# A change to a kernel

A Trainium2 kernel in raw Bass. Each change is traced through the code before it is run; then its result is given, and at the end why.

## The inputs

From the reference program:

~~~python
kernel_name = 'mk_metaformer_d2_conv_nhwc128_r4_13f1d5'
~~~

The reference program's inputs, by name, type and shape:

~~~text
x: float32 [1, 128, 128, 32]
L0_conv_mask: float32 [1, 128, 128]
L0_conv_ln1_w: float32 [32]
L0_conv_ln1_b: float32 [32]
L0_conv_pi_w: float32 [32, 32]
L0_conv_pi_b: float32 [32]
L0_conv_gi_w: float32 [32, 32]
L0_conv_gi_b: float32 [32]
L0_conv_ln2_w: float32 [16]
L0_conv_ln2_b: float32 [16]
L0_conv_po_w: float32 [16, 32]
L0_conv_po_b: float32 [32]
L0_conv_go_w: float32 [16, 32]
L0_conv_go_b: float32 [32]
L0_ffn_W: float32 [32, 32]
L0_ffn_V: float32 [32, 32]
L0_ffn_gamma: float32 [32]
L0_ffn_beta: float32 [32]
L1_conv_mask: float32 [1, 128, 128]
L1_conv_ln_in_w: float32 [32]
L1_conv_ln_in_b: float32 [32]
L1_conv_w_ap: float32 [32, 32]
L1_conv_b_ap: float32 [32]
L1_conv_w_ag: float32 [32, 32]
L1_conv_b_ag: float32 [32]
L1_conv_w_bp: float32 [32, 32]
L1_conv_b_bp: float32 [32]
L1_conv_w_bg: float32 [32, 32]
L1_conv_b_bg: float32 [32]
L1_conv_ln_out_w: float32 [32]
L1_conv_ln_out_b: float32 [32]
L1_conv_w_z: float32 [32, 32]
L1_conv_b_z: float32 [32]
L1_conv_w_g: float32 [32, 32]
L1_conv_b_g: float32 [32]
L1_ffn_router_w: float32 [32, 8]
L1_ffn_router_b: float32 [8]
L1_ffn_expert_w: float32 [8, 32, 32]
L1_ffn_expert_b: float32 [8, 32]
~~~

## The kernel

This version passes the check below. Parts that the changes do not touch are left out, as marked.

~~~python
from contextlib import ExitStack
import concourse.bass as bass
from concourse import mybir
ALU = mybir.AluOpType
ACT = mybir.ActivationFunctionType
AX = mybir.AxisListType
F32 = mybir.dt.float32
BF16 = mybir.dt.bfloat16
I32 = mybir.dt.int32
P = 128
C = 32
D2 = C // 2
S = P // C
TILES = P // S
HALF = P // 2
GROUP = 4
GROUPS = TILES // GROUP
BANK = 512
EXPERTS = 8
CHUNK = 16
NCHUNKS = P * P // CHUNK
FIRST = 4
SWEPT = CHUNK - FIRST
EPS_LN = 1e-5
EPS_C = 1e-6
STEPS = 16
POOL_SLOTS = 1
SAME = 2.0 ** -22
ROOT = float(0x5F3759DF)
CUBIC = 0.375
RAW = {"A": (0, 64), "C": (64, 192), "G": (192, 224), "Z": (224, 256), "R": (256, 264),
       "E": (264, 520), "W": (520, 552), "V": (552, 584), "gamma": (584, 585), "beta": (585, 586)}
NRAW = 586
RAW_O = (520, 584)
NROW = 584
LN_OF = {"A": 0, "C": 1, "G": 1, "Z": 2, "R": None, "E": None}
def build(nc, a, out):
    ctx = ExitStack()
    with ctx:
        def sb(name, shape, dt=F32):
            return ctx.enter_context(nc.sbuf_tensor(name, shape, dt))
        def sem(name):
            return ctx.enter_context(nc.semaphore(name))
# ... lines 44 to 49 left out
        xn = sb("xn", [P, 2, GROUP, P])
# ... lines 51 to 53 left out
        mask_c = sb("mask_c", [P, P])
        sums = sb("sums", [P, P])
        var = sb("var", [P, P])
        sd = sb("sd", [P, P])
        rstd = sb("rstd", [P, P])
# ... lines 59 to 118 left out
        ps = ctx.enter_context(nc.psum_tensor("ps", [P, 8 * BANK], F32))
        def bank(b, n=1):
            return ps[:, b * BANK:(b + n) * BANK]
# ... lines 122 to 154 left out
        f_prod = sem("f_prod")
        f_kept = sem("f_kept")
        s_step = [sem(f"s_step{st}") for st in range(2)]
        s_state = [sem(f"s_state{st}") for st in range(2)]
        r_step = [sem(f"r_step{st}") for st in range(2)]
        r_state = [sem(f"r_state{st}") for st in range(2)]
        ends_kept = sem("ends_kept")
        ends_again = sem("ends_again")
        flag_turned = sem("flag_turned")
        flag_set = sem("flag_set")
        y_turn = sem("y_turn")
        y_added = sem("y_added")
        d_logits = sem("d_logits")
        chosen = sem("chosen")
        d_exp = sem("d_exp")
        y_again = sem("y_again")
        halves = sem("halves")
        gate_ready = sem("gate_ready")
        gate_kept = sem("gate_kept")
        bn_act = sem("bn_act")
        bn_done = sem("bn_done")
        bn_var = sem("bn_var")
        block = ctx.enter_context(nc.Block())
        steps = [0]
        def chain(eng, ins):
            steps[0] += 1
            ins.then_inc(dve_step, 1)
            eng.wait_ge(dve_step, steps[0])
        class Norm:
            def __init__(self, name, chans, scale, eps):
                self.chans, self.scale, self.eps = chans, scale, eps
                self.squared = sem(name + "_squared")
                self.done = sem(name + "_done")
        QUARTERS = 4
        QT = P // QUARTERS
        def bcast(v, n):
            return v.unsqueeze(2).to_broadcast([P, v.shape[1], n])
        PIECES = ((0, 32), (32, 64), (64, 128))
        LAST = len(PIECES) - 1
        WHOLE = -1
        def piece(t, p):
            lo, hi = (0, P) if p == WHOLE else PIECES[p]
            return t[:, lo:hi]
        def quarter(t, q):
            return t[:, q * QT:(q + 1) * QT]
        def quarter_of(t, q, chans):
            return t[:, 0:P * chans].rearrange("p (j c) -> p j c", c=chans)[:, q * QT:(q + 1) * QT, :]
        def take_sum(dve, nm, src, q, ready):
            ready(q)
            dve.tensor_reduce(quarter(sums, q), quarter(src, q), AX.X, ALU.add)
        def take_square(act, nm, src, q, ready):
            ready(q)
            act.activation(quarter_of(squares, q, nm.chans), quarter(src, q), ACT.Square).then_inc(nm.squared, 1)
        def take_squares(dve, nm, q):
            dve.wait_ge(nm.squared, q + 1)
            return dve.tensor_reduce(quarter(var, q), quarter_of(squares, q, nm.chans), AX.X, ALU.add)
        def take_var(dve, nm, p):
            n = nm.chans
            chain(dve, dve.scalar_tensor_tensor(piece(newton, p), piece(sums, p), -nm.scale / (n * n), piece(sums, p),
                                                ALU.mult, ALU.mult))
            chain(dve, dve.scalar_tensor_tensor(piece(newton, p), piece(var, p), nm.scale / n, piece(newton, p),
                                                ALU.mult, ALU.add))
            chain(dve, dve.tensor_scalar(piece(sd, p), piece(newton, p), 0.0, nm.eps, ALU.max, ALU.add))
            take_rstd(dve, nm, p)
        def take_rstd(dve, nm, p):
            v, y, t = piece(sd, p), piece(rstd, p), piece(newton, p)
            chain(dve, dve.tensor_scalar(y.bitcast(I32), v.bitcast(I32), -0.5, ROOT, ALU.mult, ALU.add))
            chain(dve, dve.tensor_tensor(t, y, y, ALU.mult))
            chain(dve, dve.tensor_tensor(t, t, v, ALU.mult))
            chain(dve, dve.scalar_tensor_tensor(t, t, -10.0 / 3, t, ALU.add, ALU.mult))
            chain(dve, dve.scalar_tensor_tensor(y, t, 5.0, y, ALU.add, ALU.mult))
            chain(dve, dve.tensor_tensor(t, y, y, ALU.mult))
            chain(dve, dve.scalar_tensor_tensor(t, t, -0.5 * CUBIC ** 3, v, ALU.mult, ALU.mult))
            dve.scalar_tensor_tensor(y, t, 1.5 * CUBIC, y, ALU.add, ALU.mult).then_inc(nm.done, 1)
        def fused_dve(dve, nm, src, ready, scale, gate, meanwhile=None, late=None, after={}):
            def reduce(q):
                take_sum(dve, nm, src, q, ready)
                chain(dve, take_squares(dve, nm, q))
            reduce(0)
            if meanwhile:
                meanwhile()
            take_var(dve, nm, 0)
            dve.wait_ge(nm.done, 1)
            scale(0, 0, True)
            scale(1, 1, True)
            reduce(1)
            take_var(dve, nm, 1)
            dve.wait_ge(nm.done, 2)
            scale(2, 0, False)
            gate(0, 0, True)
            scale(3, 1, False)
            reduce(2)
            gate(1, 1, True)
            reduce(3)
            take_var(dve, nm, 2)
            dve.wait_ge(nm.done, 3)
            if after:
                for g in range(4, GROUPS + 2):
                    if g < GROUPS:
                        scale(g, g % 2, False)
                    gate(g - 2, g % 2, False)
                    if g - 2 in after:
                        after[g - 2]()
                return
            with dve.Fori(2, GROUPS // 2) as it:
                for b in range(2):
                    scale(2 * it + b, b, False)
                    gate(2 * it + b - 2, b, False)
            if late:
                late()
            gate(GROUPS - 2, 0, False)
            gate(GROUPS - 1, 1, False)
        def fused_pool(pool, nm, work):
            with pool.Fori(0, GROUPS // 2) as it:
                work(2 * it, 0, False)
                work(2 * it + 1, 1, False)
        def fused_act(act, nm, src, ready, copy, gate, after={}):
            take_square(act, nm, src, 0, ready)
            take_square(act, nm, src, 1, ready)
            copy(0, 0, True)
            take_square(act, nm, src, 2, ready)
            copy(1, 1, True)
            gate(0, 0, True)
            take_square(act, nm, src, 3, ready)
            copy(2, 0, False)
            gate(1, 1, True)
            copy(3, 1, False)
            gate(2, 0, False)
            for g in range(4, GROUPS):
                copy(g, g % 2, False)
                if g in after:
                    after[g]()
                gate(g - 1, (g - 1) % 2, False)
            gate(GROUPS - 1, 1, False)
        both = dict(scale=1.0 + EPS_LN, eps=EPS_LN * EPS_C)
# ... lines 290 to 292 left out
        n_c = Norm("nc", C, **both)
        n_z = Norm("nz", C, 1.0, EPS_LN)
        n_d = Norm("nd", C, 1.0, EPS_LN)
        def x_q(q):
            return x[:, q * QT:(q + 1) * QT, :]
        x_flat = x[:, :, :].rearrange("p j c -> p (j c)")
        prod_t = prod[:, :].rearrange("p (j c) -> p j c", c=C)
        pair_t = prod[:, 0:P * D2].rearrange("p (j c) -> p j c", c=D2)
        class Proj:
            def __init__(self, name):
                self.scaled = sem(name + "_scaled")
                self.turned = sem(name + "_turned")
                self.copied = sem(name + "_copied")
                self.projected = sem(name + "_projected")
                self.gates = sem(name + "_gates")
                self.masked = sem(name + "_masked")
                self.used = sem(name + "_used")
                self.added = sem(name + "_added")
        p_a, p_o, p_b, p_c, p_z, p_d = (Proj(n) for n in ("pa", "po", "pb", "pc", "pz", "pd"))
        def groups(eng, head, tail, last=True):
            head(0, 0, True)
            head(1, 1, True)
            tail(0, 0, True)
            with eng.Fori(1, GROUPS // 2) as it:
                head(2 * it, 0, False)
                tail(2 * it - 1, 1, False)
                head(2 * it + 1, 1, False)
                tail(2 * it, 0, False)
            tail(GROUPS - 1, 1, False)
        def groups_straight(eng, head, tail):
            for g in range(GROUPS):
                head(g, g % 2, g < 2)
                if g:
                    tail(g - 1, (g - 1) % 2, g - 1 < 2)
            tail(GROUPS - 1, 1, False)
        def groups_ahead(eng, head, tail):
            head(0, 0, True)
            head(1, 1, True)
# ... lines 331 to 340 left out
        def nothing(g, s, early):
            pass
        def scale_group(dve, pj, width, of):
            ntok = 16
            def f(g, s, early):
                if not early:
                    dve.wait_ge(pj.turned, g - 1)
                src = of[:, 0:P * width].rearrange("p (g t c) -> p g t c", t=ntok, c=width)
                r = rstd[:, :].rearrange("p (g t) -> p g t", t=ntok)
                dst = xn[:, s, :, :].rearrange("p a b -> p (a b)")[:, 0:ntok * width]
                rg = r[:, bass.ds(g, 1), :].rearrange("p a t -> p (a t)")
                dve.tensor_tensor(dst.rearrange("p (t c) -> p t c", c=width),
                                  src[:, bass.ds(g, 1), :, :].rearrange("p a t c -> p (a t) c"),
                                  bcast(rg, width), ALU.mult).then_inc(pj.scaled, 1)
            return f
        def turn_group(pe, pj, tiles=GROUP):
            def f(g, s, early):
                pe.wait_ge(pj.scaled, g + 1)
                if not early:
                    pe.wait_ge(pj.copied, g - 1)
                for t in range(tiles):
                    ins = pe.transpose(bank(s)[:, t * P:(t + 1) * P], xn[:, s, t, :], ident[:, :])
                ins.then_inc(pj.turned, 1)
            return f
        def copy_group(act, pj, tiles=GROUP):
            def f(g, s, early):
                act.wait_ge(pj.turned, g + 1)
                if not early:
                    act.wait_ge(pj.projected, g - 1)
                act.activation(xt[:, s, 0:tiles, :].rearrange("p a b -> p (a b)"),
                               bank(s)[:, 0:tiles * P], ACT.Copy).then_inc(pj.copied, 1)
            return f
        def row(v):
            return v.rearrange("(a n) -> a n", a=1)
        def col(v):
            return v.rearrange("(n a) -> n a", a=1)
        def weights_a():
            return [(lnv[:, 0:1], col(a["L0_conv_ln1_w"])),
                    (raw[0:C, 0:C], a["L0_conv_pi_w"]),
                    (raw[0:C, C:2 * C], a["L0_conv_gi_w"]),
                    (lnv[:, 1:2], col(a["L0_conv_ln1_b"])),
                    (raw[C:C + 1, 0:C], row(a["L0_conv_pi_b"])),
                    (raw[C:C + 1, C:2 * C], row(a["L0_conv_gi_b"]))]
# ... lines 384 to 407 left out
        def _(sp):
            def load_x(q):
                sp.dma_start(x_q(q), a["x"][0, :, q * QT:(q + 1) * QT, :]).then_inc(ld_x[q], 16)
            load_x(0)
            load_x(1)
            for dst, src in weights_a()[3:]:
                sp.dma_start(dst, src).then_inc(ld_a, 16)
            load_x(2)
            load_x(3)
            sp.dma_start(mask_a[:, :], a["L0_conv_mask"][0]).then_inc(ld_m, 16)
            for dst, src in weights():
                sp.dma_start(dst, src).then_inc(ld_w, 16)
            sp.dma_start(mask_c[:, :], a["L1_conv_mask"][0]).then_inc(ld_mc, 16)
            for g in range(GROUPS):
                sp.wait_ge(p_d.added, 4 * (g + 1))
                sp.dma_start(out[0, :, 16 * g:16 * g + 16, :], x[:, 16 * g:16 * g + 16, :]).then_inc(stored, 16)
            sp.wait_ge(stored, 16 * GROUPS)
        def split_rows(eng, chained, lo, hi):
            c = slice(lo, hi)
            chained(eng, eng.tensor_copy(b_hi[:, c], b_full[:, c]))
            chained(eng, eng.tensor_tensor(b_rest[:, c], b_full[:, c], b_hi[:, c], ALU.subtract))
            chained(eng, eng.tensor_copy(b_mid[:, c], b_rest[:, c]))
            chained(eng, eng.tensor_tensor(b_rest2[:, c], b_rest[:, c], b_mid[:, c], ALU.subtract))
            chained(eng, eng.tensor_scalar(rows[:, c], b_hi[:, c], third[:, 0:1], None, ALU.mult))
            chained(eng, eng.tensor_scalar(b_mid[:, c], b_mid[:, c], third[:, 1:2], None, ALU.mult))
            chained(eng, eng.tensor_scalar(b_rest2[:, c], b_rest2[:, c], third[:, 2:3], None, ALU.mult))
            chained(eng, eng.tensor_tensor(rows[:, c], rows[:, c], b_mid[:, c], ALU.add))
            chained(eng, eng.tensor_tensor(rows[:, c], rows[:, c], b_rest2[:, c], ALU.add))
        def block_diag(eng, dst, src, blk, nb, cols):
            return eng.tensor_tensor(dst, src.unsqueeze(1).to_broadcast([P, nb, cols]),
                                     blk[:, :].unsqueeze(2).to_broadcast([P, nb, cols]), ALU.mult)
        @block.gpsimd
        def _(pool):
            psteps = [0]
            def then(eng, ins):
                psteps[0] += 1
                ins.then_inc(pool_step, 1)
                eng.wait_ge(pool_step, psteps[0])
            def select(t, w, op, fill, base, mult, pattern):
                v = t[:, :].rearrange("p (a b) -> p a b", b=w) if w else t[:, :]
                return pool.affine_select(out=v, in_=v, compare_op=op, fill=fill, base=base,
                                          pattern=pattern, channel_multiplier=mult)
            pool.memset(blk4[:, :], 1.0)
            pool.memset(blk8[:, :], 1.0)
# ... lines 452 to 465 left out
            for e in range(EXPERTS):
                pool.memset(rank[:, e:e + 1], float(EXPERTS - e))
            def mask_gated(pj, msk, chans, per):
                def f(g, s, early):
                    n = 16 // per
                    if msk is mask_a:
                        pool.wait_ge(ld_m, 16)
                    for h in range(per):
                        pool.wait_ge(pj.used, per * g + h + 1)
                        m = msk[:, :].rearrange("p (g k) -> p g k", k=n)[:, bass.ds(per * g + h, 1), :]
                        v = gated[:, 0:chans, :].rearrange("p o (g k) -> p g o k", k=n)
                        v = v[:, bass.ds(per * g + h, 1), :, :].rearrange("p a o k -> p (a o) k")
                        pool.tensor_tensor(v, v, m.to_broadcast([P, chans, n]), ALU.mult).then_inc(pj.masked, 1)
                return f
# ... lines 480 to 487 left out
            def add_out(pj):
                def f(g, s, early):
                    pool.wait_ge(pj.used, g + 1)
                    v = x[:, :, :].rearrange("p (g t) c -> p g (t c)", t=16)[:, bass.ds(g, 1), :]
                    v = v.rearrange("p a n -> p (a n)")
                    pool.tensor_tensor(v, v, sg[:, s, :], ALU.add).then_inc(pj.added, 1)
                return f
            def mask_and_add(g, s, early):
                pool.wait_ge(p_o.used, g + 1)
                m = mask_a[:, :].rearrange("p (g t) -> p g t", t=16)[:, bass.ds(g, 1), :]
                v = sg[:, s, :].rearrange("p (t o) -> p t o", o=C)
                pool.tensor_tensor(v, v, bcast(m.rearrange("p a t -> p (a t)"), C),
                                   ALU.mult).then_inc(p_o.masked, 1)
                pool.wait_ge(p_o.masked, g + 1)
                add_out(p_o)(g, s, early)
            with pool.Fori(0, GROUPS // 2) as it:
                mask_and_add(2 * it, 0, False)
                mask_and_add(2 * it + 1, 1, False)
            pool.wait_ge(bn_dve, 4)
            split_rows(pool, then, 64, 520)
            for h in range(2):
                block_diag(pool, w_c[:, h, :, :], rep_w[:, 64 + 64 * h:128 + 64 * h], blk4, S, 2 * C)
            block_diag(pool, w_g[:, :, :], rep_w[:, 192:224], blk4, S, C)
            block_diag(pool, w_z[:, :, :], rep_w[:, 224:256], blk4, S, C)
            block_diag(pool, w_r[:, :, :], rep_w[:, 256:264], blk4, S, EXPERTS)
            then(pool, block_diag(pool, w_e[:, :, :], rep_w[:, 264:520], blk4, S, EXPERTS * C))
            pool.drain().then_inc(rest_built, 1)
            pool.wait_ge(ld_mc, 16)
            fused_pool(pool, n_c, mask_gated(p_c, mask_c, 2 * C, 2))
            fused_pool(pool, n_z, add_out(p_z))
            def scale_d(p):
                pool.wait_ge(n_d.done, p + 1)
                lo, hi = PIECES[p]
                for g in range(lo // 16, hi // 16):
                    scale_group(pool, p_d, C, x_flat)(g, g % 2, g < 2)
            for p in range(len(PIECES)):
                scale_d(p)
            def reduce_experts(u, s):
                m = mixed[:, s, :, :, :]
                n = EXPERTS // 2
                mine = m[:, S - POOL_SLOTS:S, :, :]
                pool.wait_ge(weighed, u + 1)
                pool.tensor_tensor(mine[:, :, 0:n, :], mine[:, :, 0:n, :], mine[:, :, n:2 * n, :],
                                   ALU.add).then_inc(halved, 1)
                pool.wait_ge(p_d.used, u + 1)
                for lvl in range(2):
                    pool.wait_ge(halved, 3 * u + lvl + 1)
                    n //= 2
                    pool.tensor_tensor(m[:, :, 0:n, :], m[:, :, 0:n, :], m[:, :, n:2 * n, :],
                                       ALU.add).then_inc(halved, 1)
                pool.wait_ge(halved, 3 * u + 3)
                v = x[:, :, :].rearrange("p (u t) c -> p u t c", t=S)[:, bass.ds(u, 1), :, :]
                v = v.rearrange("p a t c -> p (a t) c")
                pool.tensor_tensor(v, v, m[:, :, 0, :], ALU.add).then_inc(p_d.added, 1)
            with pool.Fori(0, TILES // 2) as it:
                reduce_experts(2 * it, 0)
                reduce_experts(2 * it + 1, 1)
        def flat(t, J):
            return t[:, bass.ds(J, 1), :].rearrange("p a i -> p (a i)") if not isinstance(J, int) else t[:, J, :]
        def sweep_pe(pe, stepped, state, base, first=False):
            def summed(st, k, b):
                return bank(2 + 2 * st + b)[:, 0:P]
            def step(k, b):
                for st in range(2):
                    pe.matmul(summed(st, k, b), w_bs[:, :], flat(x_cm, CHUNK * st + k), start=True,
                              stop=False, skip_group_check=True)
                for st in range(2):
                    pe.wait_ge(state[st], base + k)
                    pe.matmul(summed(st, k, b), v_t[:, :], flat(y_cm, CHUNK * st + k - 1), start=False,
                              stop=True, skip_group_check=True).then_inc(stepped[st], 1)
            if first:
                for st in range(2):
                    pe.matmul(summed(st, FIRST, FIRST % 2), w_bs[:, :], x_cm[:, CHUNK * st + FIRST, :],
                              start=True, stop=True, skip_group_check=True).then_inc(stepped[st], 1)
                begin = FIRST + 1
            else:
                pe.matmul(summed(0, 0, 0), w_bs[:, :], x_cm[:, 0, :], start=True, stop=False,
                          skip_group_check=True)
                pe.matmul(summed(0, 0, 0), v_next[:, :], ends[:, 1:P + 1], start=False, stop=False,
                          skip_group_check=True)
                pe.matmul(summed(0, 0, 0), v_wrap[:, :], ends[:, 0:P], start=False, stop=True,
                          skip_group_check=True).then_inc(stepped[0], 1)
                pe.matmul(summed(1, 0, 0), w_bs[:, :], x_cm[:, CHUNK, :], start=True, stop=False,
                          skip_group_check=True)
                pe.matmul(summed(1, 0, 0), v_t[:, :], ends[:, P + 1:2 * P + 1], start=False, stop=True,
                          skip_group_check=True).then_inc(stepped[1], 1)
                begin = 1
            for k in range(begin, begin + 3):
                step(k, k % 2)
            body = (CHUNK - begin - 3) // 2
            with pe.Fori(0, 2) as it:
                for k in range(body):
                    step(body * it + begin + 3 + k, (begin + 3 + k) % 2)
        def sweep_act(act, stepped, state, base, first=0):
            for k in range(first, CHUNK):
                for st in range(2):
                    act.wait_ge(stepped[st], base + k + 1)
                    act.activation(y_cm[:, CHUNK * st + k, :], bank(2 + 2 * st + k % 2)[:, 0:P],
                                   ACT.Sigmoid, bias=bn[:, 9:10]).then_inc(state[st], 1)
        def keep_ends(dve, signal):
            dve.tensor_copy(ends[:, 1:P + 1], y_cm[:, 2 * CHUNK - 1, :])
            dve.tensor_copy(ends[:, P + 1:2 * P + 1], y_cm[:, CHUNK - 1, :]).then_inc(signal, 1)
        def logits_at(q):
            return 0 if isinstance(q, int) and q == 0 else QUARTERS - q
        @block.tensor
        def _(pe):
            def repeat(dst, src, lhs, signal=None):
                ins = pe.matmul(dst, lhs, src, start=True, stop=True, skip_group_check=True)
                if signal:
                    ins.then_inc(signal, 1)
# ... lines 598 to 634 left out
                def f(g, s, early):
                    pe.wait_ge(pj.copied, g + 1)
                    if not early:
                        pe.wait_ge(pj.used, g - 1)
                    for h in range(2):
                        b = bank(2 + 2 * s + h)
                        bias_into(b, key)
                        for t in range(per):
                            n = BANK // per
                            ins = pe.matmul(b[:, t * n:(t + 1) * n], xt[:, s, per * h + t, :], mms,
                                            start=False, stop=(t == per - 1), skip_group_check=True)
                    ins.then_inc(pj.projected, 1)
# ... lines 647 to 703 left out
            def wx(g, s, early):
                pe.wait_ge(p_b.copied, g + 1)
                if not early:
                    pe.wait_ge(p_b.used, g - 1)
                v = x_cm.rearrange("p (g t) i -> p g (t i)", t=GROUP)[:, bass.ds(g, 1), :]
                pe.matmul(bank(2 + s), w_bt[:, :], v.rearrange("p a n -> p (a n)"), start=True,
                          stop=True).then_inc(p_b.projected, 1)
# ... lines 711 to 722 left out
            def turn_y(g):
                for t in range(GROUP):
                    ins = pe.transpose(bank(g)[:, t * P:(t + 1) * P], y_cm[:, GROUP * g + t, :], ident[:, :])
                return ins
            for st in range(2):
                pe.wait_ge(s_state[st], SWEPT + CHUNK)
            for g in (0, 1, 2):
                turn_y(g).then_inc(y_turn, 1)
            pe.wait_ge(ends_kept, 2)
            pe.transpose(bank(6)[0:1, 0:P], dmax[:, :], ident[:, :]).then_inc(flag_turned, 1)
            for g in (3, 4, 5, 7):
                turn_y(g).then_inc(y_turn, 1)
            pe.wait_ge(flag_set, 1)
            again = pe.value_load(flag_i[0:1, 0:1], min_val=0, max_val=1)
            with pe.If(again > 0):
# ... lines 738 to 742 left out
                for g in (0, 1, 2, 3, 4, 5, 7):
                    turn_y(g).then_inc(y_again, 1)
            turn_y(6).then_inc(y_turn, 1)
            pe.wait_ge(rest_built, 1)
            def project_c(g, s, early):
                pe.wait_ge(p_c.copied, g + 1)
                bias_into(bank(6 + s), "G")
                gv = bank(6 + s).rearrange("p (h r t n) -> p h t r n", h=2, r=2, t=2)
# ... lines 751 to 755 left out
                for h in range(2):
                    if not (early and s == 0):
                        pe.wait_ge(p_c.used, 2 * g + h - 1)
                    bias_halves((bank(2 + 2 * h), bank(3 + 2 * h)), "C")
                    for t in range(2):
                        for r in range(2):
                            rs = slice(HALF * r, HALF * r + HALF)
                            d = bank(2 + 2 * h + r).rearrange("p (h t n) -> p h t n", h=2, t=2)[:, :, t, :]
                            ins = pe.matmul(d, xt[rs, s, 2 * h + t, :],
                                            w_c[rs, :, 2 * r:2 * r + 2, :].rearrange("p h s c -> p h (s c)"),
                                            start=False, stop=(t == 1), skip_group_check=True)
                    ins.then_inc(halves, 1)
            groups(pe, turn_group(pe, p_c), project_c)
            pe.wait_ge(p_c.masked, 2 * GROUPS)
            def c_products(q):
                b = bank(4 + q % 2)
                pe.wait_ge(f_copy_a, q + 1)
                pe.wait_ge(f_copy_v, q + 1)
                if q >= 2:
                    pe.wait_ge(f_kept, q - 1)
                for t in range(4):
                    ins = pe.matmul(b[:, t * P:(t + 1) * P], gated_t[:, 4 * q + t, :],
                                    gated_t[:, C + 4 * q + t, :], start=True, stop=True, skip_group_check=True)
                ins.then_inc(f_prod, 1)
            for q in range(8):
# ... lines 781 to 792 left out
            def project_z(g, s, early):
                pe.wait_ge(p_z.copied, g + 1)
                if not early:
                    pe.wait_ge(p_z.used, g - 1)
                bias_into(bank(2 + s), "Z")
                for t in range(GROUP):
                    ins = pe.matmul(bank(2 + s)[:, t * P:(t + 1) * P], xt[:, s, t, :],
                                    w_z[:, :, :].rearrange("p s c -> p (s c)"), start=False,
                                    stop=(t == 3), skip_group_check=True)
                ins.then_inc(p_z.projected, 1)
# ... lines 803 to 820 left out
            def experts(u):
                s = u % 2
                if u >= 2:
                    pe.wait_ge(weighed, u - 1)
                bias_halves((bank(4 + 2 * s), bank(5 + 2 * s)), "E")
                for r in range(2):
                    rs = slice(HALF * r, HALF * r + HALF)
                    ins = pe.matmul(bank(4 + 2 * s + r), xd[rs, u, :],
                                    w_e[rs, 2 * r:2 * r + 2, :].rearrange("p s n -> p (s n)"),
                                    start=False, stop=True, skip_group_check=True)
                ins.then_inc(p_d.projected, 1)
# ... lines 832 to 842 left out
        def _(act):
            for dst, src in weights_a()[:3]:
                act.dma_start(dst, src).then_inc(ld_a, 16)
            def gates(pj, nbank):
                def f(g, s, early):
                    act.wait_ge(pj.projected, g + 1)
                    if not early:
                        act.wait_ge(gates_free[pj], g - 1)
                    v = bank(2 + 2 * s, 2).rearrange("p (t h n) -> p t h n", h=2, n=nbank)[:, :, 1, :]
                    act.activation(sg[:, s, :].rearrange("p (t n) -> p t n", n=nbank), v,
                                   ACT.Sigmoid).then_inc(pj.gates, 1)
                return f
            def gates_o(g, s, early):
                act.wait_ge(p_o.projected, g + 1)
                if not early:
                    act.wait_ge(p_o.added, g - 1)
                v = bank(2 + 2 * s, 2).rearrange("p (r h t n) -> p r h t n", r=2, h=2, t=2)[:, :, 1, :, :]
                act.activation(sg[:, s, :].rearrange("p (t r n) -> p r t n", t=2, r=2), v,
                               ACT.Sigmoid).then_inc(p_o.gates, 1)
            gates_free = {p_a: p_a.used}
            def x_loaded(p):
                act.wait_ge(ld_x[p], 16)
            fused_act(act, n_a, x, x_loaded, copy_group(act, p_a), gates(p_a, P))
            def keep_weights():
                act.wait_ge(w_repeated, 1)
                act.activation(rep_w[:, :], bank(6, 2)[:, 0:NRAW + 2 * C], ACT.Copy)
                act.activation(b_full[:, 520:584], bank(7)[:, 256:320], ACT.Copy)
                act.activation(b_full[:, 64:520], bank(0)[:, 0:456], ACT.Copy).then_inc(w_kept, 1)
            keep_weights()
            for n, q in enumerate((0, 2)):
                act.wait_ge(e_turn, q + 1)
                act.activation(gated_t[:, 4 * q:4 * q + 4, :].rearrange("p a b -> p (a b)"),
                               bank(q + 1), ACT.Copy).then_inc(e_copy_a, 1)
            for n in range(2):
                act.wait_ge(e_prod, n + 1)
                b = 2 - 2 * n
                act.activation(pair_t[:, :, 4 * b:4 * b + 4],
                               bank(4 + b).rearrange("p (d j) -> p j d", j=P), ACT.Copy).then_inc(pair_a, 1)
            def pair_ready(p):
                if p == 0:
                    act.wait_ge(pair_a, 2)
                    act.wait_ge(pair_v, 2)
            def x_summed(q):
                act.wait_ge(p_o.added, 2 * (q + 1))
# ... lines 887 to 889 left out
            def keep_wv():
                act.wait_ge(wv_turned, 1)
                act.activation(w_bt[:, :], bank(6)[:, 0:P], ACT.Copy)
                act.activation(v_t[:, :], bank(6)[:, P:2 * P], ACT.Copy)
                act.activation(v_next[:, C:P], bank(6)[:, P:2 * P - C], ACT.Copy)
                act.activation(v_wrap[P - C:P, 0:C], bank(6)[P - C:P, 2 * P - C:2 * P],
                               ACT.Copy).then_inc(wv_kept, 1)
            for q in range(2, QUARTERS):
                take_square(act, n_b, x, q, x_summed)
            keep_wv()
            def copy_b(g, s, early):
                act.wait_ge(p_b.turned, g + 1)
                v = x_cm.rearrange("p (g t) i -> p g (t i)", t=GROUP)[:, bass.ds(g, 1), :]
                act.activation(v.rearrange("p a n -> p (a n)"), bank(s), ACT.Copy).then_inc(p_b.copied, 1)
            groups_straight(act, copy_b, nothing)
            act.wait_ge(bn_var, 1)
# ... lines 906 to 916 left out
            def copy_c(g, s, early):
                act.wait_ge(p_c.turned, g + 1)
                if not early:
                    act.wait_ge(halves, 2 * g - 2)
                act.activation(xt[:, s, :, :].rearrange("p a b -> p (a b)"), bank(s),
                               ACT.Copy).then_inc(p_c.copied, 1)
            def gates_c(g, s, early):
                act.wait_ge(gate_ready, g + 1)
                v = out_gate[:, :, :].rearrange("p (g t) c -> p g (t c)", t=16)[:, bass.ds(g, 1), :]
                act.activation(v.rearrange("p a n -> p (a n)"), bank(6 + s), ACT.Sigmoid)\
                   .then_inc(gate_kept, 1)
                for h in range(2):
                    act.wait_ge(halves, 2 * g + h + 1)
                    if not (early and s == 0):
                        act.wait_ge(p_c.used, 2 * g + h - 1)
                    v = bank(2 + 2 * h, 2).rearrange("p (r h n) -> p r h n", h=2, n=2 * P)[:, :, 0, :]
                    act.activation(sg[:, h, :].rearrange("p (r n) -> p r n", n=2 * P), v,
                                   ACT.Sigmoid).then_inc(p_c.gates, 1)
            def y_summed(p):
                act.wait_ge(y_added, p + 1)
            fused_act(act, n_c, x, y_summed, copy_c, gates_c)
            def keep(q):
                act.wait_ge(f_prod, q + 1)
                act.activation(prod_t[:, :, 4 * q:4 * q + 4],
                               bank(4 + q % 2).rearrange("p (c j) -> p j c", j=P), ACT.Copy).then_inc(f_kept, 1)
            for q in range(8):
                act.wait_ge(f_turn, q + 1)
                act.activation(gated_t[:, 4 * q:4 * q + 4, :].rearrange("p a b -> p (a b)"), bank(q % 2),
                               ACT.Copy).then_inc(f_copy_a, 1)
                if q:
                    keep(q - 1)
            keep(7)
            def prod_ready(p):
                if p == 0:
                    act.wait_ge(f_kept, 8)
            def z_summed(p):
                act.wait_ge(p_z.added, 2 * (p + 1))
# ... lines 954 to 956 left out
            def copy_d(g, s, early):
                act.wait_ge(p_d.turned, g + 1)
                v = xd.rearrange("p (g t) i -> p g (t i)", t=GROUP)[:, bass.ds(g, 1), :]
                act.activation(v.rearrange("p a n -> p (a n)"), bank(s), ACT.Copy).then_inc(p_d.copied, 1)
            def exp_d(q):
                act.wait_ge(chosen, STEPS * q + 2)
                act.activation(pr[:, q * QT:(q + 1) * QT, :], lg[:, q * QT:(q + 1) * QT, :],
                               ACT.Exp).then_inc(d_exp, 1)
# ... lines 965 to 977 left out
        def _(dve):
# ... lines 979 to 987 left out
            def ln_weights(lo, hi, n):
                dve.tensor_copy(lhs_b[0:C, n, :], lnv[:, 2 * n + 1:2 * n + 2].to_broadcast([C, P]))
                return dve.tensor_scalar(raw_s[:, lo:hi], raw[0:C, lo:hi], lnv[:, 2 * n:2 * n + 1], None,
                                         ALU.mult)
            def x_ready(p):
                dve.wait_ge(ld_x[p], 16)
                if p == 0:
                    dve.wait_ge(ld_a, 16 * len(weights_a()))
                    ln_weights(0, 64, 0).then_inc(a_scaled, 1)
            def build_a():
                dve.wait_ge(a_repeated, 2)
                dve.wait_ge(consts, 1)
                for h in range(2):
                    block_diag(dve, w_a[:, h, :, :], bank(6)[:, C * h:C * (h + 1)], blk4, S, C)
                dve.tensor_scalar(avg4[:, :], bank(7)[:, 0:P], 1.0 / S, None, ALU.mult)
                chain(dve, dve.tensor_copy(b_full[:, 0:64], bank(6)[:, 64:128]))
                split_rows(dve, chain, 0, 64)
                dve.tensor_copy(rows_a[:, :, :, :], rows[:, 0:64].rearrange("p (h o) -> p h o", h=2)
                                .unsqueeze(2).to_broadcast([P, 2, S, C])).then_inc(a_built, 1)
            def gate_a(g, s, early):
                dve.wait_ge(p_a.gates, g + 1)
                v = bank(2 + 2 * s, 2).rearrange("p (u h s o) -> p u h s o", u=4, h=2, s=S)[:, :, 0, :, :]
                o = gated[:, 0:C, :].rearrange("p o (g k) -> p g k o", k=16)[:, bass.ds(g, 1), :, :]
                o = o.rearrange("p a (u s) o -> p (a u) s o", s=S)
                dve.tensor_tensor(o, v, sg[:, s, :].rearrange("p (u s o) -> p u s o", u=4, s=S),
                                  ALU.mult).then_inc(p_a.used, 1)
# ... lines 1014 to 1035 left out
            def pair_ready(p):
                if p == 0:
                    dve.wait_ge(pair_a, 2)
                    dve.wait_ge(pair_v, 2)
            def gate_o(g, s, early):
                dve.wait_ge(p_o.gates, g + 1)
                v = bank(2 + 2 * s, 2).rearrange("p (r h t n) -> p r h t n", r=2, h=2, t=2)[:, :, 0, :, :]
                w = sg[:, s, :].rearrange("p (t r n) -> p r t n", t=2, r=2)
                dve.tensor_tensor(w, v, w, ALU.mult).then_inc(p_o.used, 1)
            def x_added(q):
                dve.wait_ge(p_o.added, 2 * (q + 1))
            def whole_b(q):
                take_sum(dve, n_b, x, q, x_added)
                return take_squares(dve, n_b, q)
# ... lines 1050 to 1057 left out
            take_var(dve, n_b, WHOLE)
            dve.wait_ge(n_b.done, 1)
            def scale_b(g, s, early):
                if not early:
                    dve.wait_ge(p_b.turned, g - 1)
                src = x_flat.rearrange("p (s g t c) -> p g s t c", s=S, t=GROUP, c=C)
                r = rstd[:, :].rearrange("p (s g t) -> p g s t", s=S, t=GROUP)
                src = src[:, bass.ds(g, 1), :, :, :].rearrange("p a s t c -> p (a s) t c")
                r = r[:, bass.ds(g, 1), :, :].rearrange("p a s t -> p (a s) t")
                dve.tensor_tensor(xn[:, s, :, :].rearrange("p t (s c) -> p s t c", s=S), src,
                                  r.unsqueeze(3).to_broadcast([P, S, GROUP, C]), ALU.mult)\
                   .then_inc(p_b.scaled, 1)
            def stats_b(g, s, early):
                dve.wait_ge(p_b.projected, g + 1)
                dve.bn_stats(bst[:, bass.ds(g, 1), :].rearrange("p a n -> p (a n)"), bank(2 + s)).then_inc(p_b.used, 1)
            groups_ahead(dve, scale_b, stats_b)
            dve.wait_ge(w_kept, 1)
# ... lines 1075 to 1079 left out
            chain(dve, dve.tensor_tensor(bn[:, 1:2], bn[:, 1:2], bn[:, 1:2], ALU.mult))
            dve.tensor_tensor(bn[:, 2:3], mv[:, 1:2], bn[:, 1:2], ALU.add).then_inc(bn_dve, 1)
            dve.wait_ge(bn_pe, 2)
            dve.tensor_scalar(bn[:, 3:4], bank(4)[:, 0:1], EPS_LN, None, ALU.add).then_inc(bn_var, 1)
            dve.wait_ge(bn_act, 1)
            chain(dve, dve.reciprocal(bn[:, 5:6], bn[:, 4:5]))
# ... lines 1086 to 1105 left out
            chain(dve, dve.tensor_reduce(flag[:, 0:1], bank(6)[0:1, 0:P], AX.X, ALU.max))
            chain(dve, dve.tensor_scalar(flag[:, 1:2], flag[:, 0:1], SAME, None, ALU.is_gt))
            dve.tensor_copy(flag_i[:, :], flag[:, 1:2]).then_inc(flag_set, 1)
            dve.wait_ge(flag_set, 1)
            again = dve.value_load(flag_i[0:1, 0:1], min_val=0, max_val=1)
            with dve.If(again > 0):
                keep_ends(dve, ends_again)
                with dve.Fori(1, NCHUNKS - 1) as n:
                    for st in range(2):
                        dve.wait_ge(r_state[st], n * CHUNK)
                    keep_ends(dve, ends_again)
                dve.wait_ge(y_again, GROUPS - 1)
            def add_y(q):
                dve.wait_ge(y_turn, GROUPS)
                v = ps[:, :].rearrange("p (k s c) -> p s k c", s=S, c=C)[:, q, :, :]
                dve.tensor_tensor(x_q(q), x_q(q), v, ALU.add).then_inc(y_added, 1)
                dve.wait_ge(y_added, q + 1)
            def y_ready(p):
                if p == 0:
                    for n in range(QUARTERS):
                        add_y(n)
            def gate_c(g, s, early):
                for h in range(2):
                    dve.wait_ge(p_c.gates, 2 * g + h + 1)
                    v = bank(2 + 2 * h, 2).rearrange("p (u h s o) -> p u h s o", u=2, h=2, s=S)[:, :, 1, :, :]
                    o = gated[:, :, :].rearrange("p o (g k) -> p g k o", k=8)[:, bass.ds(2 * g + h, 1), :, :]
                    o = o.rearrange("p a (u s) o -> p (a u) s o", s=S)
                    dve.tensor_tensor(o, v, sg[:, h, :].rearrange("p (u s o) -> p u s o", u=2, s=S),
                                      ALU.mult).then_inc(p_c.used, 1)
            def scale_c(g, s, early):
                if not early:
                    dve.wait_ge(p_c.turned, g - 1)
                src = x_flat.rearrange("p (g t c) -> p g t c", t=16, c=C)[:, bass.ds(g, 1), :, :]
                src = src.rearrange("p a t c -> p (a t) c")
                rg = rstd[:, :].rearrange("p (g t) -> p g t", t=16)[:, bass.ds(g, 1), :]
                rg = rg.rearrange("p a t -> p (a t)")
                for h in range(2):
                    dst = xn[:, s, 2 * h:2 * h + 2, :].rearrange("p t (r n) -> p r t n", r=2)
                    ins = dve.tensor_tensor(dst.rearrange("p r t (s c) -> p r t s c", c=C),
                                            src[:, 8 * h:8 * h + 8, :]
                                            .rearrange("p (r t s) c -> p r t s c", r=2, t=2),
                                            bcast(rg[:, 8 * h:8 * h + 8], C)
                                            .rearrange("p (r t s) c -> p r t s c", r=2, t=2), ALU.mult)
                ins.then_inc(p_c.scaled, 1)
            fused_dve(dve, n_c, x, y_ready, scale_c, gate_c)
            for q in range(8):
                dve.wait_ge(f_turn, q + 1)
                dve.tensor_copy(gated_t[:, C + 4 * q:C + 4 * q + 4, :].rearrange("p a b -> p (a b)"),
                                bank(2 + q % 2)).then_inc(f_copy_v, 1)
            def gate_z(g, s, early):
                dve.wait_ge(p_z.projected, g + 1)
                if not early:
                    dve.wait_ge(p_z.added, g - 1)
                v = out_gate[:, :, :].rearrange("p (g t) c -> p g (t c)", t=16)[:, bass.ds(g, 1), :]
                dve.tensor_tensor(sg[:, s, :], bank(2 + s), v.rearrange("p a n -> p (a n)"),
                                  ALU.mult).then_inc(p_z.used, 1)
            def z_added(p):
                dve.wait_ge(p_z.added, 2 * (p + 1))
            fused_dve(dve, n_z, prod_t, lambda p: dve.wait_ge(f_kept, 8), scale_group(dve, p_z, C, prod), gate_z,
                      after={3: lambda: take_sum(dve, n_d, x, 0, z_added),
                             4: lambda: chain(dve, take_squares(dve, n_d, 0)),
# ... lines 1167 to 1172 left out
            def choose(q, n):
                def of(t):
                    return t.rearrange("p (q j) e -> p q j e", q=QUARTERS)[:, bass.ds(q, 1), :, :]\
                        .rearrange("p a j e -> p (a j) e")
                def small(m):
                    return red[:, m, :].rearrange("p (q j) -> p q j", q=QUARTERS)[:, bass.ds(q, 1), :]\
                        .rearrange("p a j -> p (a j)")
                def each(m):
                    return bcast(small(m), EXPERTS)
# ... lines 1182 to 1184 left out
                if n == 0:
                    dve.wait_ge(d_logits, 1 if isinstance(q, int) and q == 0 else QUARTERS)
                else:
                    dve.wait_ge(chosen, STEPS * q + n)
# ... lines 1189 to 1223 left out
            def weigh(u, s, early):
                dve.wait_ge(p_d.projected, u + 1)
                if not early:
                    dve.wait_ge(p_d.added, u - 1)
                w = wgt[:, :, :].rearrange("p (u s) e -> p u (s e)", s=S)[:, bass.ds(u, 1), :]
                w = w.rearrange("p a n -> p (a n)")
                dve.tensor_tensor(mixed[:, s, :, :, :].rearrange("p s e c -> p (s e) c"),
                                  bank(4 + 2 * s, 2).rearrange("p (n c) -> p n c", c=C),
                                  w.unsqueeze(2).to_broadcast([P, S * EXPERTS, C]), ALU.mult)\
                   .then_inc(weighed, 1)
            def first_sum(u, s):
                dve.wait_ge(weighed, u + 1)
                m = mixed[:, s, 0:S - POOL_SLOTS, :, :]
                h = EXPERTS // 2
                dve.tensor_tensor(m[:, :, 0:h, :], m[:, :, 0:h, :], m[:, :, h:EXPERTS, :],
                                  ALU.add).then_inc(p_d.used, 1)
            def weigh_quarter(q, first, last):
                for v in range(TILES // QUARTERS):
                    u = TILES // QUARTERS * q + v
                    weigh(u, v % 2, first and v < 2)
                    if not last:
                        choose(q + 1, 2 * v)
                    first_sum(u, v % 2)
                    if not last:
                        choose(q + 1, 2 * v + 1)
# ... lines 1249 to 1257 left out
_INS = ["x", "L0_conv_mask", "L0_conv_ln1_w", "L0_conv_ln1_b", "L0_conv_pi_w", "L0_conv_pi_b", "L0_conv_gi_w",
# ... lines 1259 to 1264 left out
def kernel(**inputs):
# ... lines 1266 to 1271 left out
    for name in _INS:
        v = _np.ascontiguousarray(inputs[name])
        arrays[f"in_{name}_dram"] = v
        args[name] = nc.dram_tensor(f"in_{name}_dram", v.shape, _mybir.dt.from_np(v.dtype),
                                    kind="ExternalInput").ap()
    out = nc.dram_tensor("out_0_dram", (1, P, P, C), _mybir.dt.float32, kind="ExternalOutput").ap()
# ... lines 1278 to 1281 left out
~~~

## The check

Each version is built for the chip and then run in the instruction-level simulator with its race detector on. The run must end, and the outputs must be finite and agree with the reference within bounds. A version can fail by a data race, a semaphore race, a deadlock, NaN or inf, wrong values, a read of memory that it has not written, or a refusal by the build. The simulator fills memory that was never written with NaN and refuses most reads of bytes that still belong to an earlier tile.

## Change 1, to the kernel above

~~~diff
--- before.py
+++ after.py
@@ -164,6 +164,8 @@
         flag_set = sem("flag_set")
         y_turn = sem("y_turn")
         y_added = sem("y_added")
+        y_kept = sem("y_kept")
+        y_pooled = sem("y_pooled")
         d_logits = sem("d_logits")
         chosen = sem("chosen")
         d_exp = sem("d_exp")
@@ -353,6 +355,23 @@
                                   src[:, bass.ds(g, 1), :, :].rearrange("p a t c -> p (a t) c"),
                                   bcast(rg, width), ALU.mult).then_inc(pj.scaled, 1)
             return f
+        def scale_halves(eng):
+            def f(g, s, early):
+                if not early:
+                    eng.wait_ge(p_c.turned, g - 1)
+                src = x_flat.rearrange("p (g t c) -> p g t c", t=16, c=C)[:, bass.ds(g, 1), :, :]
+                src = src.rearrange("p a t c -> p (a t) c")
+                rg = rstd[:, :].rearrange("p (g t) -> p g t", t=16)[:, bass.ds(g, 1), :]
+                rg = rg.rearrange("p a t -> p (a t)")
+                for h in range(2):
+                    dst = xn[:, s, 2 * h:2 * h + 2, :].rearrange("p t (r n) -> p r t n", r=2)
+                    ins = eng.tensor_tensor(dst.rearrange("p r t (s c) -> p r t s c", c=C),
+                                            src[:, 8 * h:8 * h + 8, :]
+                                            .rearrange("p (r t s) c -> p r t s c", r=2, t=2),
+                                            bcast(rg[:, 8 * h:8 * h + 8], C)
+                                            .rearrange("p (r t s) c -> p r t s c", r=2, t=2), ALU.mult)
+                ins.then_inc(p_c.scaled, 1)
+            return f
         def turn_group(pe, pj, tiles=GROUP):
             def f(g, s, early):
                 pe.wait_ge(pj.scaled, g + 1)
@@ -436,6 +455,12 @@
         def block_diag(eng, dst, src, blk, nb, cols):
             return eng.tensor_tensor(dst, src.unsqueeze(1).to_broadcast([P, nb, cols]),
                                      blk[:, :].unsqueeze(2).to_broadcast([P, nb, cols]), ALU.mult)
+        def y_turned(r, b):
+            v = ps[:, :].rearrange("p (k s c) -> p s k c", s=S, c=C)
+            return v[:, 2 * r:2 * r + 2, 16 * b:16 * b + 16, :]
+        def y_part(t, r, b):
+            v = t.rearrange("p (s k) c -> p s k c", s=S)
+            return v[:, 2 * r:2 * r + 2, 16 * b:16 * b + 16, :]
         @block.gpsimd
         def _(pool):
             psteps = [0]
@@ -513,7 +538,23 @@
             then(pool, block_diag(pool, w_e[:, :, :], rep_w[:, 264:520], blk4, S, EXPERTS * C))
             pool.drain().then_inc(rest_built, 1)
             pool.wait_ge(ld_mc, 16)
-            fused_pool(pool, n_c, mask_gated(p_c, mask_c, 2 * C, 2))
+            mask_of_c = mask_gated(p_c, mask_c, 2 * C, 2)
+            scale_late = scale_halves(pool)
+            for b in (1, 0):
+                pool.wait_ge(y_kept, 2 - b)
+                pool.tensor_tensor(y_part(x[:, :, :], 1, b), y_part(x[:, :, :], 1, b), y_part(prod_t, 1, b),
+                                   ALU.add).then_inc(y_pooled, 1)
+            pool.wait_ge(n_c.done, 2)
+            scale_late(2, 0, False)
+            scale_late(3, 1, False)
+            mask_of_c(0, 0, True)
+            mask_of_c(1, 1, True)
+            pool.wait_ge(n_c.done, 3)
+            for g in range(4, GROUPS):
+                scale_late(g, g % 2, False)
+                mask_of_c(g - 2, g % 2, False)
+            mask_of_c(GROUPS - 2, 0, False)
+            mask_of_c(GROUPS - 1, 1, False)
             fused_pool(pool, n_z, add_out(p_z))
             def scale_d(p):
                 pool.wait_ge(n_d.done, p + 1)
@@ -765,6 +806,7 @@
                                             w_c[rs, :, 2 * r:2 * r + 2, :].rearrange("p h s c -> p h (s c)"),
                                             start=False, stop=(t == 1), skip_group_check=True)
                     ins.then_inc(halves, 1)
+            pe.wait_ge(y_kept, 2)
             groups(pe, turn_group(pe, p_c), project_c)
             pe.wait_ge(p_c.masked, 2 * GROUPS)
             def c_products(q):
@@ -933,7 +975,14 @@
                     act.activation(sg[:, h, :].rearrange("p (r n) -> p r n", n=2 * P), v,
                                    ACT.Sigmoid).then_inc(p_c.gates, 1)
             def y_summed(p):
-                act.wait_ge(y_added, p + 1)
+                if p < 2:
+                    act.wait_ge(y_added, 2)
+                else:
+                    act.wait_ge(y_pooled, 2)
+            act.wait_ge(y_turn, GROUPS)
+            act.activation(y_part(prod_t, 1, 1), y_turned(1, 1), ACT.Copy).then_inc(y_kept, 1)
+            act.wait_ge(y_added, 1)
+            act.activation(y_part(prod_t, 1, 0), y_turned(1, 0), ACT.Copy).then_inc(y_kept, 1)
             fused_act(act, n_c, x, y_summed, copy_c, gates_c)
             def keep(q):
                 act.wait_ge(f_prod, q + 1)
@@ -1115,15 +1164,6 @@
                         dve.wait_ge(r_state[st], n * CHUNK)
                     keep_ends(dve, ends_again)
                 dve.wait_ge(y_again, GROUPS - 1)
-            def add_y(q):
-                dve.wait_ge(y_turn, GROUPS)
-                v = ps[:, :].rearrange("p (k s c) -> p s k c", s=S, c=C)[:, q, :, :]
-                dve.tensor_tensor(x_q(q), x_q(q), v, ALU.add).then_inc(y_added, 1)
-                dve.wait_ge(y_added, q + 1)
-            def y_ready(p):
-                if p == 0:
-                    for n in range(QUARTERS):
-                        add_y(n)
             def gate_c(g, s, early):
                 for h in range(2):
                     dve.wait_ge(p_c.gates, 2 * g + h + 1)
@@ -1132,22 +1172,35 @@
                     o = o.rearrange("p a (u s) o -> p (a u) s o", s=S)
                     dve.tensor_tensor(o, v, sg[:, h, :].rearrange("p (u s o) -> p u s o", u=2, s=S),
                                       ALU.mult).then_inc(p_c.used, 1)
-            def scale_c(g, s, early):
-                if not early:
-                    dve.wait_ge(p_c.turned, g - 1)
-                src = x_flat.rearrange("p (g t c) -> p g t c", t=16, c=C)[:, bass.ds(g, 1), :, :]
-                src = src.rearrange("p a t c -> p (a t) c")
-                rg = rstd[:, :].rearrange("p (g t) -> p g t", t=16)[:, bass.ds(g, 1), :]
-                rg = rg.rearrange("p a t -> p (a t)")
-                for h in range(2):
-                    dst = xn[:, s, 2 * h:2 * h + 2, :].rearrange("p t (r n) -> p r t n", r=2)
-                    ins = dve.tensor_tensor(dst.rearrange("p r t (s c) -> p r t s c", c=C),
-                                            src[:, 8 * h:8 * h + 8, :]
-                                            .rearrange("p (r t s) c -> p r t s c", r=2, t=2),
-                                            bcast(rg[:, 8 * h:8 * h + 8], C)
-                                            .rearrange("p (r t s) c -> p r t s c", r=2, t=2), ALU.mult)
-                ins.then_inc(p_c.scaled, 1)
-            fused_dve(dve, n_c, x, y_ready, scale_c, gate_c)
+            scale_c = scale_halves(dve)
+            def sum_c(q):
+                dve.tensor_reduce(quarter(sums, q), x_q(q), AX.X, ALU.add)
+            dve.wait_ge(y_turn, GROUPS)
+            dve.tensor_tensor(y_part(x[:, :, :], 0, 0), y_part(x[:, :, :], 0, 0), y_turned(0, 0),
+                              ALU.add).then_inc(y_added, 1)
+            dve.wait_ge(y_kept, 1)
+            dve.tensor_tensor(y_part(x[:, :, :], 0, 1), y_part(x[:, :, :], 0, 1), y_turned(0, 1),
+                              ALU.add).then_inc(y_added, 1)
+            dve.wait_ge(y_added, 2)
+            sum_c(0)
+            chain(dve, take_squares(dve, n_c, 0))
+            take_var(dve, n_c, 0)
+            dve.wait_ge(n_c.done, 1)
+            scale_c(0, 0, True)
+            scale_c(1, 1, True)
+            sum_c(1)
+            chain(dve, take_squares(dve, n_c, 1))
+            take_var(dve, n_c, 1)
+            gate_c(0, 0, True)
+            dve.wait_ge(y_pooled, 2)
+            sum_c(2)
+            take_squares(dve, n_c, 2)
+            gate_c(1, 1, True)
+            sum_c(3)
+            chain(dve, take_squares(dve, n_c, 3))
+            take_var(dve, n_c, 2)
+            for g in range(2, GROUPS):
+                gate_c(g, g % 2, False)
             for q in range(8):
                 dve.wait_ge(f_turn, q + 1)
                 dve.tensor_copy(gated_t[:, C + 4 * q:C + 4 * q + 4, :].rearrange("p a b -> p (a b)"),
~~~

### Trace

1. The diff, in order.
- New semaphores `y_kept` and `y_pooled`.
- `scale_halves(eng)`: the old `scale_c` body with the engine as a parameter; it touches `x`, `rstd`, `xn`, `p_c.turned`, `p_c.scaled`.
- `y_turned(r, b)` and `y_part(t, r, b)`: views of `ps`, and of `x` or `prod_t`.
- GpSimd: two adds into `x` from `prod_t`, then scaling of groups 2..7 and masks, in place of `fused_pool`.
- PE: `pe.wait_ge(y_kept, 2)` before the p_c groups.
- ACT: two copies from PSUM to `prod_t`; a new `y_summed`.
- DVE: `add_y`, `y_ready`, `scale_c` and the `fused_dve` call for `n_c` go; a straight sequence replaces them.

2. Shapes. TILES = 32, GROUPS = 8. `ps` has 4096 columns, (k 32, s 4, c 32), and a bank holds four k. `y_turned(r, 0)` therefore lies in banks 0-3 and `y_turned(r, 1)` in banks 4-7, with s = 2r, 2r+1. `y_part` maps token j = 32s + k, so r=0 is tokens 0..63 and r=1 is 64..127. The removed code added `v[:, q]` over k to `x_q(q)`, which is the same mapping. Both sides have shape [P, 2, 16, 32]. The values agree, since an ACT Copy of fp32 followed by an add leaves the sum unchanged.

3. Do ACT and DVE meet in a bank? Both wait for `y_turn` 8, and PE issues 3 + 4 + 1 = 8 increments, bank 6 last. ACT reads banks 4-7 while DVE reads banks 0-3. Then ACT executes `act.wait_ge(y_added, 1)` before banks 0-3, and DVE executes `dve.wait_ge(y_kept, 1)` before banks 4-7. The Trainium skill's PSUM page makes even read against read in one bank and quadrant a collision; these two waits keep the pairs in different halves. Neither first access waits on the other, so the swap cannot lock.

4. Does PE overwrite banks too soon? Its next transposes go to banks 0 and 1, after `y_kept` 2. That covers both ACT reads, and the first DVE add through ACT's wait on `y_added` 1. The second DVE add (banks 4-7) is not covered by `y_kept`. However `turn_group` waits `p_c.scaled` 1, which DVE gives after `dve.wait_ge(y_added, 2)`. The writes of `project_c` to banks 2-7 come later still, after `p_c.copied`. Closed by `pe.wait_ge(pj.scaled, g + 1)`.

5. GpSimd adds. For b=1 the wait is `y_kept` 1, for b=0 it is 2, matching ACT's order (1,1), (1,0). Operands are `x` and `prod_t`, both SBUF, so legal for an engine without PSUM. While the pool reads (1,1), tokens 80-95 and 112-127, ACT writes (1,0), tokens 64-79 and 96-111: disjoint bytes. Was `prod_t` busy? Columns 2048..4095 lie outside `pair_t`, which is columns 0..2047. The next writer is ACT's `keep`, and ACT has itself waited `y_pooled` 2 in `y_summed`. Every element read was written by ACT first.

6. Who may still read `x` tokens 64..127 from before? The `n_b` squares are earlier on ACT and ordered by `y_kept`. DVE's `scale_b` reads precede `p_b.scaled`, then PE, then `y_turn`, ACT and `y_kept`. New readers: DVE's `sum_c(2)` waits `y_pooled` 2, and ACT squares 2 and 3 wait the same. Pool groups 4..7 read after `n_c.done` 3, which follows DVE's wait on `y_pooled` 2. Groups 2 and 3 read DVE's tokens 32..63 after `n_c.done` 2, itself after `y_added` 2.

7. `p_c.scaled` now has two incrementing engines. Can PE's wait for 2 be met by the pool? DVE issues groups 0 and 1, then `sum_c(1)`, the chained squares and `take_var`, whose last instruction gives `n_c.done` 2. The pool waits for that before group 2. The VectorE queue is strict FIFO, and chained waits on later DVE instructions lie between. So counts 1, 2 are DVE's and 3..8 the pool's.

8. `rstd` pieces: groups 0,1 use tokens 0..31 (`done` 1), groups 2,3 use 32..63 (`done` 2), groups 4..7 use 64..127 (`done` 3). `xn` slots: group 2 waits `p_c.turned` 1, group 3 waits 2, group 7 waits 6. The removed DVE wait on `n_c.done` 2 guarded DVE's own scaling, now gone; `take_var` for piece 2 touches other columns.

9. `take_squares(dve, n_c, 2)` is no longer chained. Is `var` read early? `gate_c(1)`, `sum_c(3)` and a chained reduction stand between it and `take_var(dve, n_c, 2)`. The Trainium skill's VectorE page says one intervening op, or a semaphore, removes a stale read. Both are there.

10. Deadlock, first trips. ACT: squares 0 and 1, copy 0, square 2 (`y_pooled` 2, which needs only `y_kept`), copy 1, gate 0, square 3, copy 2. DVE: `gate_c(0)` needs gates 1, 2, which ACT gives after copy 1. ACT copy 2 needs `turned` 3, which needs the pool's group 2, which needs `done` 2, already given before `gate_c(0)`. PE's `head(2)` follows `tail(0)`. `gate_c(1)` needs gates 3, 4: PE `tail(1)` follows `head(2)`, and it waits `used` 1, 2 from `gate_c(0)`. Square 3 precedes ACT's copy 2, so `take_var` of piece 2 gets `squared` 4.

11. Pool order: scale 2, scale 3, masks 0, 1 (`used` 1..4), `done` 3, scale 4, mask 2, scale 5, mask 3, and so on. Middle: mask 3 needs `used` 8, hence ACT gate 3, after copy 4, hence `scaled` 5, already issued; PE `tail(3)` needs `head(4)` only. Last: scale 7 waits `turned` 6; mask 5 needs ACT gate 5, after copy 6, with `scaled` 7 given before it; masks 6 and 7 follow copy 7. `p_c.masked` reaches 16. No cycle appears; the left-out lines of `project_c` are unchanged and not judged.

12. Legality of scaling on GpSimd: all operands are SBUF fp32. `dst` merges to (r, t, 64) per partition, `src` to one run, and the broadcast to (8, 32), three free dimensions at most, matching the three-dimension layout the Trainium skill names for tensor_tensor. `early` False with integer g fits `bass.ds`.

13. Handover to `n_z`: DVE's early writes to `xn` and `rstd` follow `f_turn`, given by PE after `p_c.masked` 16, so after every pool scale and turn. Pool writes of `x` in `add_out(p_z)` wait `p_z.used`, after DVE's and ACT's reads of `x`.

14. Nothing found fails. The riskiest access is the split PSUM evacuation by ACT and DVE; `act.wait_ge(y_added, 1)` and `dve.wait_ge(y_kept, 1)` close it, and the handover of `p_c.scaled` is closed by `pool.wait_ge(n_c.done, 2)`. The forecast is that the version passes.

Verdict before the run: it passes the check (chance of passing: 87 in 100).

### Result

The version passed the check. It also gave the right result on a Trainium2 chip.

## Why change 1 passed

A near version failed with a data race:

~~~text
PsumBankConflict: PSUM bank conflict (core 0): Activation READ(ps) and the earlier DVE READ(ps) both use PSUM bank 0, partitions 0-31, and nothing orders them: the earlier instruction is DVE instruction #213 and engine Activation is only synchronized with DVE instructions through #212.
Prior Instruction I-3039 : DVE TensorTensor wait:S[y_turn]>=8 out=[dt.float32@x_set:[[4096, 128], [1, 1024]]] in=[dt.float32@x_set:[[4096, 128], [1, 1024]], dt.float32@ps_set:[[4096, 128], [128, 32], [1, 32]]] op=AluOpType.add  update:S[y_added]++1
[cut]
~~~

From that version to this one (the hunks that bear on the fault; one other is left out):

~~~diff
--- before.py
+++ after.py
@@ -456,4 +456,10 @@
             return eng.tensor_tensor(dst, src.unsqueeze(1).to_broadcast([P, nb, cols]),
                                      blk[:, :].unsqueeze(2).to_broadcast([P, nb, cols]), ALU.mult)
+        def y_turned(r, b):
+            v = ps[:, :].rearrange("p (k s c) -> p s k c", s=S, c=C)
+            return v[:, 2 * r:2 * r + 2, 16 * b:16 * b + 16, :]
+        def y_part(t, r, b):
+            v = t.rearrange("p (s k) c -> p s k c", s=S)
+            return v[:, 2 * r:2 * r + 2, 16 * b:16 * b + 16, :]
         @block.gpsimd
         def _(pool):
@@ -579,6 +586,4 @@
         def flat(t, J):
             return t[:, bass.ds(J, 1), :].rearrange("p a i -> p (a i)") if not isinstance(J, int) else t[:, J, :]
-        def y_quarter(q):
-            return ps[:, :].rearrange("p (k s c) -> p s k c", s=S, c=C)[:, q, :, :]
         def sweep_pe(pe, stepped, state, base, first=False):
             def summed(st, k, b):
@@ -972,11 +977,11 @@
             def y_summed(p):
                 if p < 2:
-                    act.wait_ge(y_added, p + 1)
+                    act.wait_ge(y_added, 2)
                 else:
-                    act.wait_ge(y_pooled, p - 1)
+                    act.wait_ge(y_pooled, 2)
             act.wait_ge(y_turn, GROUPS)
-            for q in (2, 3):
-                act.activation(quarter(prod_t, q),
-                               y_quarter(q), ACT.Copy).then_inc(y_kept, 1)
+            act.activation(y_part(prod_t, 1, 1), y_turned(1, 1), ACT.Copy).then_inc(y_kept, 1)
+            act.wait_ge(y_added, 1)
+            act.activation(y_part(prod_t, 1, 0), y_turned(1, 0), ACT.Copy).then_inc(y_kept, 1)
             fused_act(act, n_c, x, y_summed, copy_c, gates_c)
             def keep(q):
@@ -1160,8 +1165,4 @@
                     keep_ends(dve, ends_again)
                 dve.wait_ge(y_again, GROUPS - 1)
-            def add_y(q):
-                dve.wait_ge(y_turn, GROUPS)
-                dve.tensor_tensor(x_q(q), x_q(q), y_quarter(q), ALU.add).then_inc(y_added, 1)
-                dve.wait_ge(y_added, q + 1)
             def gate_c(g, s, early):
                 for h in range(2):
@@ -1175,6 +1176,11 @@
             def sum_c(q):
                 dve.tensor_reduce(quarter(sums, q), x_q(q), AX.X, ALU.add)
-            add_y(0)
-            add_y(1)
+            dve.wait_ge(y_turn, GROUPS)
+            dve.tensor_tensor(y_part(x[:, :, :], 0, 0), y_part(x[:, :, :], 0, 0), y_turned(0, 0),
+                              ALU.add).then_inc(y_added, 1)
+            dve.wait_ge(y_kept, 1)
+            dve.tensor_tensor(y_part(x[:, :, :], 0, 1), y_part(x[:, :, :], 0, 1), y_turned(0, 1),
+                              ALU.add).then_inc(y_added, 1)
+            dve.wait_ge(y_added, 2)
             sum_c(0)
             chain(dve, take_squares(dve, n_c, 0))
~~~

The easiest break was two engines reading one PSUM bank at once. Both ACT and DVE start their evacuation of the turned y values at `y_turn` 8. The Trainium skill's PSUM page states the rule: two engines may not use one bank and quadrant together, reads against reads included. The near version's message enforces it.

There each read was a `y_quarter`: 32 runs, 128 columns apart, so it crossed all eight banks. ACT's loop `for q in (2, 3)` waited only for `y_turn`, as did the first `add_y`. The message names a DVE add with `wait:S[y_turn]>=8`, ps pattern `[128, 32], [1, 32]`, against an Activation read in bank 0. The Activation instruction is not printed; likely it is the copy of `y_quarter(2)`.

The passing version cuts by k: `y_turned(r, 0)` lies in banks 0-3, `y_turned(r, 1)` in banks 4-7. DVE starts at `(0, 0)`, ACT at `(1, 1)`. Before the swap, `act.wait_ge(y_added, 1)` holds ACT until DVE has left banks 0-3, and `dve.wait_ge(y_kept, 1)` holds DVE until ACT has left banks 4-7. Neither first access waits for the other, so the handshake cannot lock.

The trace in hindsight. The forecast was right. Step 3 decided it: different bank halves first, then two cross waits, under the read-against-read rule that the near run shows.

Step 11 has one false phrase: "PE `tail(3)` needs `head(4)` only". `project_c` also waits for `p_c.copied` 4 and `p_c.used` 5 and 6. These come from ACT's copy 3 and DVE's `gate_c(2)`, both reached without mask 3, so no cycle follows.

Step 13 rests partly on left-out lines: the increments of `f_turn` are not printed, only the PE wait for `p_c.masked` 16 ahead of that loop. Step 12 borrows a layout stated for the Vector engine. The result settles both for this build, as it does the two-engine count on `p_c.scaled` in step 7.

To carry over. When PSUM evacuation is shared between ACT and DVE, work out which banks each strided view crosses, reads included, and check that a wait on the other engine's completion precedes every entry into a bank that engine has been using.
